# A change to a kernel

A Trainium2 kernel in raw Bass. Each change is traced through the code before it is run; then its result is given, and at the end why.

## The inputs

From the reference program:

~~~python
kernel_name = 'mk_cond_seq_d1_seqx_r2_45b632'
~~~

The reference program's inputs, by name, type and shape:

~~~text
x: float32 [2, 2048, 512]
cond_1024: float32 [2, 512]
L0_cond_Wqkv: float32 [512, 1536]
L0_cond_Wproj: float32 [512, 512]
L0_cond_bproj: float32 [512]
L0_cond_W1: float32 [512, 2048]
L0_cond_b1: float32 [2048]
L0_cond_W2: float32 [2048, 512]
L0_cond_b2: float32 [512]
L0_cond_g1: float32 [512]
L0_cond_be1: float32 [512]
L0_cond_g2: float32 [512]
L0_cond_be2: float32 [512]
L0_cond_Wada: float32 [512, 3072]
L0_cond_bada: float32 [3072]
~~~

## The kernel

This version passes the check below. Parts that the changes do not touch are left out, as marked.

~~~python
from contextlib import ExitStack
import concourse.bass as bass
from concourse import mybir
F32 = mybir.dt.float32
F32R = mybir.dt.float32r
BF16 = mybir.dt.bfloat16
ACT = mybir.ActivationFunctionType
ALU = mybir.AluOpType
AX = mybir.AxisListType
P = 128
BATCH, SEQ, D = 2, 2048, 512
HEADS, HD = 16, 32
HID = 4 * D
TOK = BATCH * SEQ
KT = D // P
HT = HID // P
CH = 512
NCH = TOK // CH
TT = CH // P
GH = P // HD
NG = BATCH * HEADS // GH
KEYT = SEQ // P
QC = SEQ // CH
SCALE = float(HD) ** -0.5
EPS = 1e-5
NEG = -1e30
LOWEST = -3e38
# ... lines 28 to 30 left out
def raw(ap):
    return ap.bitcast(F32)
def terms(a_hi, a_lo, b_hi, b_lo):
    return ((a_hi, b_hi), (a_lo, b_hi), (a_hi, b_lo))
def await_count(eng, carrier, sem, value):
    eng.wait_ge(sem, value)
    eng.sem_inc(carrier, 1)
class Common:
    def __init__(self, nc, ctx):
        def sb(name, shape, dt=F32):
            return ctx.enter_context(nc.sbuf_tensor(name, shape, dt))
        def dram(name, shape):
            return nc.dram_tensor(name, shape, F32, kind="Internal").ap()
        self.ident = sb("ident", [P, P])
# ... lines 45 to 47 left out
        self.ones = sb("ones", [P, P])
        self.vcol = sb("vcol", [P, V_ROWS])
        self.cond_t = sb("cond_t", [P, KT, BATCH])
        self.mod = sb("mod", [P, BATCH, 24])
        self.aff1 = sb("aff1", [P, BATCH, 2, KT])
        self.aff2 = sb("aff2", [P, BATCH, 2, KT])
# ... lines 54 to 60 stand in the diff
def wave(eng, body, pairs, last_differs=True):
    with eng.Fori(0, pairs - 1) as i:
        for u in range(2):
            body(2 * i + u, u, True)
    for u in range(2):
        body(2 * (pairs - 1) + u, u, u == 0)
def newton_rstd(nc, dve, link, ve, sd, r, t):
    link(nc.vector.reciprocal(r, sd))
    link(nc.vector.tensor_tensor(t, r, r, ALU.mult))
    link(nc.vector.tensor_tensor(t, t, ve, ALU.mult))
    link(nc.vector.tensor_scalar(t, t, -0.5, 1.5, ALU.mult, ALU.add))
    link(nc.vector.tensor_tensor(r, r, t, ALU.mult))
def phase_qkv(nc, K, x, cond, wada, bada, vecs, wqkv):
    with ExitStack() as ctx:
        def sb(name, shape, dt=F32):
            return ctx.enter_context(nc.sbuf_tensor(name, shape, dt))
        def pb(name, shape):
            return ctx.enter_context(nc.psum_tensor(name, shape, F32))
        def sem(name):
            return ctx.enter_context(nc.semaphore(name))
# ... lines 81 to 128 left out
        qk_stored = [sem(f"a_{n}_stored") for n in "qk"]
        v_stored = sem("a_v_stored")
        chain = sem("a_dve_chain")
        held = sem("a_wait_carrier")
        block = ctx.enter_context(nc.Block())
        @block.sync
        def _(sp):
            sp.dma_start(cnd[:, 0, :], cond).then_inc(v_loaded, 16)
            for at, v in vecs:
                n = v.shape[0] // P
                sp.dma_start(vrow[at:at + n, :], v.rearrange("(t p) -> t p", p=P)).then_inc(v_loaded, 16)
# ... lines 140 to 142 left out
            with nc.sync.Fori(0, NCH // 2) as i:
                for u in range(2):
                    n = 2 * i + u
                    await_count(sp, held, x_free, n + 1)
                    sp.dma_start(xs[:, u, :, :],
                                 x[bass.ds(n * CH, CH), :].rearrange("(t p) d -> p t d", p=P)).then_inc(x_loaded[u], 16)
        @block.gpsimd
        def _(pool):
            nc.gpsimd.memset(K.ident[:, :], 0.0).then_inc(c_ready, 1)
# ... lines 152 to 154 left out
            nc.gpsimd.memset(K.ones[:, :], 1.0).then_inc(c_ready, 1)
# ... lines 156 to 163 left out
        def _(act):
            act.wait_ge(v_loaded, 16 * (1 + len(vecs)))
            nc.scalar.activation(cnd[:, 1, :], cnd[:, 0, :], ACT.Exp, scale=-1.0).then_inc(silu_e, 1)
            act.wait_ge(w_loaded, 16 * KT)
            for t in range(KT):
                nc.scalar.activation(w_hi[:, t, :], w_raw[:, t, :], ACT.Copy).then_inc(w_hi_ready, 1)
# ... lines 170 to 172 left out
            def body(n, u, more):
                if more:
                    std(n + 1)
                for j in range(2 * KT):
                    act.wait_ge(acc_ready, NT * n + j + 1 + 1)
                    nc.scalar.activation(st_hi[:, j // KT, j % KT, :], acc[j % 4][:, :], ACT.Copy).then_inc(hi_ready, 1)
# ... lines 179 to 184 left out
                for half in range(2):
                    act.wait_ge(qk_stored[half], 32 * (n + 1))
                act.wait_ge(v_stored, 16 * (n + 1))
            def store_qk(n, half):
                act.wait_ge(acc_free, NT * n + KT * (half + 1) + 4)
                for part, st in enumerate((st_hi, st_lo)):
                    act.dma_start(K.qk[half, part, :, bass.ds(n * CH, CH)].rearrange("(t p) n -> p t n", p=P),
                                  raw(st[:, half, :, :])).then_inc(qk_stored[half], 16)
# ... lines 193 to 195 left out
        def _(dve):
# ... lines 197 to 204 left out
            nc.vector.tensor_tensor(cnd[:, 2, :], cnd[:, 1, :], cnd[:, 0, :], ALU.mult).then_inc(silu_r, 1)
# ... lines 206 to 218 left out
            for t in range(KT):
                dve.wait_ge(w_hi_ready, t + 1)
                nc.vector.tensor_tensor(w_lo[:, t, :], w_raw[:, t, :], raw(w_hi[:, t, :]), ALU.subtract).then_inc(w_split, 1)
            dve.sem_inc(x_free, 2)
            dve.sem_inc(tp_free, 2)
            dve.sem_inc(acc_free, 4)
            base = links[0]
            CHAINS = 7
            def norm(n, u):
                at = [0]
                def lk(ins):
                    at[0] += 1
                    ins.then_inc(chain, 1)
                    dve.wait_ge(chain, n * CHAINS + base + at[0])
# ... lines 233 to 236 left out
                dve.sem_inc(held, 1)
# ... lines 238 to 240 left out
                nc.vector.tensor_scalar(ve[:, :], mv[:, :, 1], EPS, None, ALU.add).then_inc(var_ready, 1)
# ... lines 242 to 244 left out
                for t in range(TT):
                    nc.vector.tensor_scalar(xn[:, t, :], xs[:, u, t, :], mv[:, t, 0:1], rstd[:, t:t + 1],
                                            ALU.subtract, ALU.mult).then_inc(xn_ready, 1)
                dve.wait_ge(xn_ready, TT * (n + 1))
                dve.sem_inc(x_free, 1)
            def modulate(n, u, t):
                b = n // (NCH // BATCH)
                dve.wait_ge(tp_ready, n * KT + t + 1 + 1)
                nc.vector.tensor_scalar(y32[:, t % 2, :], tp[t % 2][:, :], aff(b, 0, t), aff(b, 1, t),
                                        ALU.mult, ALU.add).then_inc(tp_free, 1)
# ... lines 255 to 257 left out
                nc.vector.tensor_tensor(xm_lo[:, u, t, :], y32[:, t % 2, :], raw(xm_hi[:, u, t, :]),
                                        ALU.subtract).then_inc(xm_ready, 1)
            def aff(b, which, t):
                if isinstance(b, int):
                    return K.aff1[:, b, which, t:t + 1]
                return K.aff1[:, bass.ds(b, 1), which, t:t + 1]
            def body(n, u, more):
                if more:
                    norm(n + 1, 1 - u)
                    dve.wait_ge(acc_ready, NT * n + 1)
                for j in range(NT):
                    if more and 0 <= j - AHEAD < KT:
                        modulate(n + 1, 1 - u, j - AHEAD)
                    if j < 2 * KT:
                        dve.wait_ge(hi_ready, 2 * KT * n + j + 1)
                        nc.vector.tensor_tensor(st_lo[:, j // KT, j % KT, :], acc[j % 4][:, :],
                                                raw(st_hi[:, j // KT, j % KT, :]), ALU.subtract).then_inc(acc_free, 1)
# ... lines 275 to 279 left out
                dve.sem_inc(v_ready, 1)
# ... lines 281 to 285 left out
        def _(pe):
            pe.wait_ge(c_ready, 9)
            pe.wait_ge(v_loaded, 16 * (1 + len(vecs)))
            nc.tensor.transpose(misc[:, 0:V_ROWS], vrow[:, :], K.ident[0:V_ROWS, 0:V_ROWS]).then_inc(small_pe, 1)
            pe.wait_ge(silu_r, 1)
            pe.wait_ge(small_dve, 1)
            for t in range(KT):
                ins = nc.tensor.transpose(misc[:, 64 + t * BATCH:64 + (t + 1) * BATCH], cnd[:, 2, t * P:(t + 1) * P],
                                          K.ident[0:BATCH, 0:BATCH])
# ... lines 295 to 302 left out
            pe.sem_inc(tp_ready, 1)
            pe.sem_inc(acc_ready, 1)
            def turn(n, t):
                pe.wait_ge(tp_free, n * KT + t + 1)
                if t == 0:
                    pe.wait_ge(xn_ready, TT * (n + 1))
                for s in range(TT):
                    ins = nc.tensor.transpose(tp[t % 2][:, s * P:(s + 1) * P], xn[:, s, t * P:(t + 1) * P], K.ident[:, :])
                ins.then_inc(tp_ready, 1)
            def body(n, u, more):
                pe.wait_ge(xm_ready, 2 * KT * (n + 1))
                for j in range(NT):
                    if more and 0 <= j - AHEAD < KT:
                        turn(n + 1, j - AHEAD)
                    pe.wait_ge(acc_free, NT * n + j + 1)
                    for t in range(KT):
                        if j < 2 * KT:
                            cols = slice(j * P, (j + 1) * P)
                            ops = terms(w_hi[:, t, cols], w_lo[:, t, cols], xm_hi[:, u, t, :], xm_lo[:, u, t, :])
                        else:
                            cols = slice((j - 2 * KT) * P, (j - 2 * KT + 1) * P)
                            ops = terms(xm_hi[:, u, t, cols], xm_lo[:, u, t, cols], w_hi[:, t, 2 * D:], w_lo[:, t, 2 * D:])
                        for k, (a, b) in enumerate(ops):
                            ins = nc.tensor.matmul(acc[j % 4][:, :], a, b, start=(t == 0 and k == 0),
                                                   stop=(t == KT - 1 and k == 2))
                    ins.then_inc(acc_ready, 1)
            for t in range(KT):
                turn(0, t)
            pe.wait_ge(w_split, KT)
# ... lines 332 to 375 stand in the diff
        def pb(name, shape):
            return ctx.enter_context(nc.psum_tensor(name, shape, F32))
        def sem(name):
# ... lines 379 to 401 stand in the diff
        m_ready = sem("b_m_ready")
        m_stored = sem("b_m_stored")
        mx_ready = sem("b_mx_ready")
        mx_free = sem("b_mx_free")
        mcol_ready = sem("b_mcol_ready")
        st_ready = sem("b_st_ready")
        exp_done = sem("b_exp_done")
        pv_done = sem("b_pv_done")
# ... lines 410 to 417 stand in the diff
        block = ctx.enter_context(nc.Block())
        def st_count(g, pairs):
            return 2 * L.NS * g + pairs + 1
        def exp_count(g, pairs):
            return 2 * L.NS * g + pairs + 2
        def pv_count(g, steps):
# ... lines 424 to 431 stand in the diff
                    body(2 * i + u, u, True)
            body(NG - 2, 0, True)
            body(NG - 1, 1, False)
        @block.sync
# ... lines 436 to 520 stand in the diff
            per_group(nc.sync, body)
        @block.gpsimd
        def _(pool):
# ... lines 524 to 622 stand in the diff
            pe.sem_inc(st_ready, 1)
# ... lines 624 to 708 stand in the diff
        def sb(name, shape, dt=F32):
            return ctx.enter_context(nc.sbuf_tensor(name, shape, dt))
        def pb(name, shape):
            return ctx.enter_context(nc.psum_tensor(name, shape, F32))
        def sem(name):
            return ctx.enter_context(nc.semaphore(name))
# ... lines 715 to 756 left out
        o_free = sem("p_o_free")
# ... lines 758 to 772 left out
        held = sem("c_wait_carrier")
        block = ctx.enter_context(nc.Block())
        @block.sync
        def _(sp):
            sp.dma_start(bias[:, :], bproj.rearrange("(a n) -> a n", a=1)).then_inc(w_loaded, 16)
            sp.dma_start(w_raw[:, :, :], wproj.rearrange("(t p) n -> p t n", p=P)).then_inc(w_loaded, 16)
            with nc.sync.Fori(0, NCH // 2) as i:
                for u in range(2):
                    n = 2 * i + u
                    b = n // (NCH // BATCH)
                    await_count(sp, held, o_free, n + 1)
                    sp.dma_start(o_in[:, u, :, :],
                                 K.o[bass.ds(b * KT, KT), :, bass.ds((n % (NCH // BATCH)) * CH, CH)].rearrange("g p n -> p g n")).then_inc(o_loaded[u], 16)
                    await_count(sp, held, x_free, n + 1)
                    sp.dma_start(xs[:, u, :, :],
                                 x[bass.ds(n * CH, CH), :].rearrange("(t p) d -> p t d", p=P)).then_inc(x_loaded[u], 16)
        @block.gpsimd
        def _(pool):
            pool.dma_start(ada[:, :, :], wada[:, M0 * P:M1 * P].rearrange("(t p) n -> p t n", p=P)).then_inc(ada_loaded, 16)
            def body(n, u):
                for t in range(KT):
# ... lines 794 to 796 left out
                    nc.gpsimd.tensor_tensor(o_lo[:, t, :], o_in[:, u, t, :], raw(o_hi[:, t, :]), ALU.subtract).then_inc(lo_ready, 1)
                pool.wait_ge(lo_ready, KT * (n + 1))
                pool.sem_inc(o_free, 1)
            pool.sem_inc(o_free, 2)
# ... lines 801 to 804 left out
        def _(act):
            act.wait_ge(w_loaded, 32)
            nc.scalar.activation(bias_hi[:, :], bias[:, :], ACT.Copy).then_inc(w_hi_ready, 1)
            nc.scalar.activation(w_hi[:, :, :], w_raw[:, :, :], ACT.Copy).then_inc(w_hi_ready, 1)
            def high(n, u):
                act.wait_ge(o_loaded[u], 16 * (n // 2) + 16)
                act.wait_ge(acc_ready, TT * n + 1)
                for t in range(KT):
                    nc.scalar.activation(o_hi[:, t, :], o_in[:, u, t, :], ACT.Copy).then_inc(hi_ready, 1)
            def body(n, u, more):
# ... lines 815 to 822 left out
                for hl, t in enumerate((xm_hi, xm_lo)):
                    act.dma_start(K.xm2[hl, :, bass.ds(n * CH, CH)].rearrange("(t p) n -> p t n", p=P),
                                  raw(t[:, :, :])).then_inc(xm_stored, 16)
                act.wait_ge(x2_stored[u], 16 * (n // 2) + 16)
                act.sem_inc(x_free, 1)
                act.wait_ge(xm_stored, 32 * (n + 1))
                act.sem_inc(xm_free, 1)
            act.sem_inc(x_free, 2)
            act.sem_inc(xm_free, 1)
# ... lines 832 to 834 left out
        def _(dve):
# ... lines 836 to 869 left out
            def body(n, u, more):
                at = [0]
# ... lines 872 to 913 left out
        def _(pe):
# ... lines 915 to 928 left out
            def project(n):
                for s in range(TT):
# ... lines 931 to 933 left out
                    cols = slice(s * P, (s + 1) * P)
# ... lines 935 to 952 left out
def phase_mlp(nc, K, w1, w2, b2, out):
    with ExitStack() as ctx:
        def sb(name, shape, dt=F32):
            return ctx.enter_context(nc.sbuf_tensor(name, shape, dt))
        def pb(name, shape):
            return ctx.enter_context(nc.psum_tensor(name, shape, F32))
        def sem(name):
            return ctx.enter_context(nc.semaphore(name))
# ... lines 961 to 996 left out
        held = sem("m_wait_carrier")
        block = ctx.enter_context(nc.Block())
        @block.sync
        def _(sp):
# ... lines 1001 to 1015 left out
        def _(pool):
            pass
        @block.scalar
        def _(act):
            act.wait_ge(b_loaded, 16)
            nc.scalar.activation(bias_hi[:, :], bias[:, :], ACT.Copy).then_inc(bias_ready, 1)
            for i in range(2 * NP):
                act.wait_ge(w_loaded, 16 * (i + 1))
                dst = (w1_hi if i % 2 == 0 else w2_hi)[:, i // 2, :, :]
# ... lines 1025 to 1035 left out
        def _(dve):
# ... lines 1037 to 1061 left out
        def _(pe):
# ... lines 1063 to 1065 left out
            def multiply(n, j):
# ... lines 1067 to 1072 left out
                for s in range(TT):
                    cols = slice(s * P, (s + 1) * P)
# ... lines 1075 to 1084 left out
            with nc.tensor.Fori(0, NCH) as n:
                pe.wait_ge(xm_loaded, 16 * (n + 1))
                for j in range(HT + LAG):
                    if j < HT:
                        pe.wait_ge(hid_free, HT * n + j + 1)
                        cols = slice((j % KT) * P, (j % KT + 1) * P)
# ... lines 1091 to 1103 left out
        K = Common(nc, ctx)
# ... lines 1105 to 1115 left out
def kernel(**inputs):
# ... lines 1117 to 1122 left out
    for name in _INS:
        a = _np.ascontiguousarray(inputs[name])
        arrays[f"in_{name}_dram"] = a
        args.append(nc.dram_tensor(f"in_{name}_dram", a.shape, _mybir.dt.from_np(a.dtype), kind="ExternalInput").ap())
    for i, (shape, dtype) in enumerate(_OUTS):
        dt = _mybir.dt.from_np(_np.dtype(dtype))
        args.append(nc.dram_tensor(f"out_{i}_dram", shape, dt, kind="ExternalOutput").ap())
# ... lines 1130 to 1132 left out
~~~

## The check

Each version is built for the chip and then run in the instruction-level simulator with its race detector on. The run must end, and the outputs must be finite and agree with the reference within bounds. A version can fail by a data race, a semaphore race, a deadlock, NaN or inf, wrong values, a read of memory that it has not written, or a refusal by the build. The simulator fills memory that was never written with NaN and refuses most reads of bytes that still belong to an earlier tile. The race detector takes semaphore waits and drains, with what follows from them, as order. Queue order serves between TensorE's matmuls and transposes, except in the row-tile case below; on another engine it does not order a compute instruction's write after an earlier compute instruction's read, whatever the distance. It also counts as data races, when nothing orders them, two engines on one PSUM bank and 32-partition quadrant, reads included; two matmuls from different row tiles of one tiling mode into one bank and quadrant; and two Pool instructions in which different Q7 cores both read or both write the same 16 partitions, the cores being counted from each operand's start partition. A wait on an engine's compute instruction covers its earlier compute instructions. Most reads of SBUF or PSUM bytes last written under another tensor's name are refused, padding included.

## Change 1, to the kernel above

~~~diff
--- before.py
+++ after.py
@@ -54,7 +54,7 @@
         self.gate = sb("gate", [P, 2, BATCH, D])
         self.qk = dram("qk_scratch", (2, 2, D, TOK))
         self.v = dram("v_scratch", (TOK, D))
-        self.m = dram("m_scratch", (NG, 2, GH * KEYT, P))
+        self.m = dram("m_scratch", (QC, 2, GH * CH))
         self.o = dram("o_scratch", (NG, P, SEQ))
         self.x2 = dram("x2_scratch", (TOK, D))
         self.xm2 = dram("xm2_scratch", (2, D, TOK))
@@ -332,44 +332,74 @@
             wave(nc.tensor, body, NCH // 2)
 class Plan:
     def __init__(self):
-        self.steps = [(c, kt) for c in range(QC) for kt in range((c + 1) * TT)]
+        self.order = list(range(QC))[::-1]
+        self.steps = [(pos, kt) for pos, c in enumerate(self.order) for kt in range((c + 1) * TT)]
         self.NS = len(self.steps)
-        self.first = [self.steps.index((c, 0)) for c in range(QC)]
-        self.last = [self.steps.index((c, (c + 1) * TT - 1)) for c in range(QC)]
-        self.jobs = [(h, qt, kc, min(CH, (qt + 1) * P - kc * CH))
-                     for h in range(GH) for qt in range(KEYT) for kc in range(qt // TT + 1)]
-        self.NJ = len(self.jobs)
-        self.JOBS = self.NJ + 2
-        self.adds, done = [], 0
+        self.last = [self.steps.index((pos, (c + 1) * TT - 1)) for pos, c in enumerate(self.order)]
+        LATER = 3
+        self.batch = [[(pos, h, t, kc, min(CH, (c * TT + t + 1) * P - kc * CH))
+                       for kc in range(c + 1)[::-1] for h in range(GH) for t in range(TT)]
+                      for pos, c in enumerate(self.order)]
+        self.opening = self.batch[0] + [0]
+        self.items = []
+        for pos in (*range(1, QC), 0):
+            start = len(self.items)
+            self.items += self.batch[pos]
+            if pos != 1:
+                self.items.insert(start + LATER, (pos or QC) - 1)
+        self.items.append(0)
+        self.NI = len(self.items)
+        DIRECT = 4
+        self.adds, self.opens, done, held = [], set(), 0, None
         self.released = []
-        for s, (c, kt) in enumerate(self.steps):
-            if c >= 1 and kt >= 2:
+        for s, (pos, kt) in enumerate(self.steps):
+            if self.direct(s, DIRECT):
+                self.released.append(done)
+                continue
+            if kt == 1:
+                self.released.append(done + 1)
+            else:
                 done += 1
                 self.adds.append(s)
-            self.released.append(done + 1 if c >= 1 and kt == 1 else done)
+                self.released.append(done)
         self.NA = done
-        weight = [CH - max(0, kt - c * TT) * P for c, kt in self.steps]
-        FROM, TO = 2, self.NS - 4
+        weight = [self.width(s) for s in range(self.NS)]
+        FROM, TO = 1, self.NS - 4
         span = sum(weight[FROM:TO])
-        cost = sum(w + 64 for *_, w in self.jobs)
-        self.jobs_at, at, spent, passed = [[] for _ in self.steps], 0, 0, 0
+        price = [P if isinstance(it, int) else it[4] + 64 for it in self.items]
+        total, spent, at, passed = sum(price), 0, 0, 0
+        self.items_at = [[] for _ in self.steps]
         for s in range(FROM, TO):
             passed += weight[s]
-            while at < self.NJ and (spent + (self.jobs[at][3] + 64) / 2) * span <= passed * cost:
-                self.jobs_at[s].append(at)
-                spent += self.jobs[at][3] + 64
+            while at < self.NI - 1 and (spent + price[at] / 2) * span <= passed * total:
+                self.items_at[s].append(at)
+                spent += price[at]
                 at += 1
-        while at < self.NJ:
-            self.jobs_at[TO - 1].append(at)
-            at += 1
-        self.turns_at = TO + 1
+        self.items_at[TO - 1] += range(at, self.NI - 1)
+        self.items_at[TO + 1].append(self.NI - 1)
+    def direct(self, s, every=4):
+        pos, kt = self.steps[s]
+        return pos == QC - 1 or kt % every == 0
     def mid(self, s):
-        c, kt = self.steps[s]
-        return max(0, kt - c * TT) * P
+        pos, kt = self.steps[s]
+        return max(0, kt - self.order[pos] * TT) * P
+    def width(self, s):
+        return CH - self.mid(s)
+    def stream(self, s, more):
+        if s >= self.NS:
+            return []
+        return [i for i in self.items_at[s] if more or self.group(0, i) == 0]
+    def group(self, g, i):
+        it = self.items[i]
+        return g + (1 if (it if isinstance(it, int) else it[0]) == 0 else 0)
+    def through(self, pos):
+        return self.items.index(self.batch[pos][-1]) + 1
 def phase_attention(nc, K):
     L = Plan()
     ROWS, MROWS = 3 * HD, 3 * HD + 2
     BUF = 4
+    INV = 4
+    MROW = GH * TT
     with ExitStack() as ctx:
         def sb(name, shape, dt=F32):
             return ctx.enter_context(nc.sbuf_tensor(name, shape, dt))
@@ -379,23 +409,22 @@
             return ctx.enter_context(nc.semaphore(name))
         k_st = sb("k_st", [P, 2, GH, SEQ], F32R)
         q_st = sb("q_st", [P, 2, GH, CH], F32R)
-        qx_st = sb("qx_st", [P, 2, SEQ], F32R)
+        qx_st = sb("qx_st", [P, 2, GH, CH], F32R)
         v_sb = sb("v_sb", [P, 2, KEYT, P])
         prob = sb("prob", [P, BUF, GH, CH])
         psum_k = sb("psum_k", [P, 2, GH, CH])
-        rinv = sb("rinv", [P, CH])
+        o_raw = sb("o_raw", [P, 2, 2, CH])
         o_sb = sb("o_sb", [P, 2, CH])
-        part = sb("part", [P, GH, KEYT, QC])
-        mcol = sb("mcol", [P, GH * KEYT])
-        m_hi = sb("m_hi", [GH * KEYT // 2, 2, P], F32R)
-        m_lo = sb("m_lo", [GH * KEYT // 2, 2, P], F32R)
+        part = sb("part", [P, 2, MROW, QC])
+        mcol = sb("mcol", [P, 2, MROW])
+        m_hi = sb("m_hi", [MROW, 2, P], F32R)
+        m_lo = sb("m_lo", [MROW, 2, P], F32R)
         st = [pb(f"st{i}", [P, 2, CH]) for i in range(2)]
         mx = [pb(f"mx{i}", [P, CH]) for i in range(2)]
         o_ps = pb("o_ps", [P, CH])
         r_ps = pb("r_ps", [P, CH])
         ones_ready = sem("b_ones_ready")
-        part_ready = sem("b_part_ready")
-        k_loaded = [[sem(f"b_k_loaded{u}{h}") for h in range(GH)] for u in range(2)]
+        k_loaded = [[sem(f"b_k_loaded{u}{kc}") for kc in range(QC)] for u in range(2)]
         v_loaded = [sem(f"b_v_loaded{u}") for u in range(2)]
         q_loaded = [sem(f"b_q_loaded{u}") for u in range(2)]
         qx_loaded = [sem(f"b_qx_loaded{u}") for u in range(2)]
@@ -410,8 +439,9 @@
         pool_added = sem("b_pool_added")
         dve_added = sem("b_dve_added")
         o_ready = sem("b_o_ready")
-        o_free = sem("b_o_free")
-        rinv_ready = sem("b_rinv_ready")
+        o_copied = sem("b_o_copied")
+        inverted = sem("b_inverted")
+        o_done = sem("b_o_done")
         o_stored = [sem(f"b_o_stored{u}") for u in range(2)]
         o_sb_free = sem("b_o_sb_free")
         held = sem("b_wait_carrier")
@@ -424,8 +454,12 @@
             return L.NS * g + steps + BUF
         def add_count(g, n):
             return L.NA * g + n + L.NA
-        def o_reuse(g, c):
-            return QC * g + 1 + (2 if c == 3 else 0)
+        def item_count(g, n):
+            return len(L.opening) + L.NI * g + n
+        def slot(i):
+            return (len(L.opening) + i) % 2
+        def o_reuse(g, pos):
+            return QC * g + 1 + (1 if pos == 2 else 0)
         def per_group(eng, body):
             with eng.Fori(0, NG // 2 - 1) as i:
                 for u in range(2):
@@ -436,85 +470,84 @@
         def _(sp):
             def place(g):
                 return g // (HEADS // GH), g % (HEADS // GH)
-            def load_k(g, u, h):
+            def load_k(g, u, kc):
                 b, gg = place(g)
+                cols = slice(kc * CH, (kc + 1) * CH)
                 for row, hl in enumerate((0, 1, 0)):
-                    sp.dma_start(raw(k_st[row * HD:(row + 1) * HD, u, h, :]),
-                                 K.qk[1, hl, bass.ds(gg * P + h * HD, HD), bass.ds(b * SEQ, SEQ)]).then_inc(k_loaded[u][h], 16)
-            def load_qx(g, h):
+                    sp.dma_start(raw(k_st[row * HD:(row + 1) * HD, u, :, cols]),
+                                 K.qk[1, hl, bass.ds(gg * P, P), bass.ds(b * SEQ + kc * CH, CH)]
+                                 .rearrange("(h r) n -> r h n", r=HD)).then_inc(k_loaded[u][kc], 16)
+            def load_queries(g, pos, dst, loaded):
                 b, gg = place(g)
                 for row, hl in enumerate((0, 0, 1)):
-                    sp.dma_start(raw(qx_st[row * HD:(row + 1) * HD, h % 2, :]),
-                                 K.qk[0, hl, bass.ds(gg * P + h * HD, HD), bass.ds(b * SEQ, SEQ)]).then_inc(qx_loaded[h % 2], 16)
+                    sp.dma_start(raw(dst[row * HD:(row + 1) * HD, pos % 2, :, :]),
+                                 K.qk[0, hl, bass.ds(gg * P, P), bass.ds(b * SEQ + L.order[pos] * CH, CH)]
+                                 .rearrange("(h r) n -> r h n", r=HD)).then_inc(loaded[pos % 2], 16)
+            def load_qx(g, pos):
+                load_queries(g, pos, qx_st, qx_loaded)
             def load_v(g, u):
                 b, gg = place(g)
                 sp.dma_start(v_sb[:, u, :, :],
                              K.v[bass.ds(b * SEQ, SEQ), bass.ds(gg * P, P)].rearrange("(t p) d -> p t d", p=P)).then_inc(v_loaded[u], 16)
-            def load_q(g, c):
-                b, gg = place(g)
-                for row, hl in enumerate((0, 0, 1)):
-                    sp.dma_start(raw(q_st[row * HD:(row + 1) * HD, c % 2, :, :]),
-                                 K.qk[0, hl, bass.ds(gg * P, P), bass.ds(b * SEQ + c * CH, CH)]
-                                 .rearrange("(h r) n -> r h n", r=HD)).then_inc(q_loaded[c % 2], 16)
-                m = K.m[g, :, :, :] if isinstance(g, int) else K.m[bass.ds(g, 1), :, :, :].rearrange("g a r n -> (g a) r n")
-                sp.dma_start(raw(q_st[ROWS:MROWS, c % 2, :, :]),
-                             m.rearrange("a (h c t) n -> a h c (t n)", h=GH, c=QC)[:, :, c, :]).then_inc(q_loaded[c % 2], 16)
-            def store_m(g):
-                await_count(sp, held, m_ready, 4 * (g + 1))
-                for half in range(2):
-                    rows = slice(half * GH * KEYT // 2, (half + 1) * GH * KEYT // 2)
-                    for hl, t in enumerate((m_hi, m_lo)):
-                        dst = K.m[g, hl, rows, :] if isinstance(g, int) else K.m[bass.ds(g, 1), hl, rows, :].rearrange("g r n -> (g r) n")
-                        sp.dma_start(dst, raw(t[:, half, :])).then_inc(m_stored, 16)
-                await_count(sp, held, m_stored, 64 * (g + 1))
-            def store_o(g, c):
-                await_count(sp, held, rinv_ready, 2 * (QC * g + c + 1))
-                dst = K.o[g, :, c * CH:(c + 1) * CH] if isinstance(g, int) else \
-                    K.o[bass.ds(g, 1), :, c * CH:(c + 1) * CH].rearrange("g r n -> (g r) n")
-                sp.dma_start(dst, o_sb[:, c % 2, :]).then_inc(o_stored[c % 2], 16)
-            def stored_o(g, c):
-                await_count(sp, held, o_stored[c % 2], 16 * (2 * g + c // 2 + 1))
+            def store_m_load_q(g, pos):
+                load_queries(g, pos, q_st, q_loaded)
+                await_count(sp, held, m_ready, 2 * (QC * g + pos + 1))
+                for hl, t in enumerate((m_hi, m_lo)):
+                    sp.dma_start(K.m[pos, hl, :].rearrange("(r n) -> r n", n=P), raw(t[:, pos % 2, :])).then_inc(m_stored, 16)
+                await_count(sp, held, m_stored, 32 * (QC * g + pos + 1) + 64)
+                sp.dma_start(raw(q_st[ROWS:MROWS, pos % 2, :, :]),
+                             K.m[pos, :, :].rearrange("a (h n) -> a h n", h=GH)).then_inc(q_loaded[pos % 2], 16)
+            def jobs_done(g, pos):
+                await_count(sp, held, mx_ready, item_count(g, L.through(pos)))
+            def steps_done(g, pos):
+                await_count(sp, held, st_ready, st_count(g, 2 * (L.last[pos] + 1)))
+            def store_o(g, pos):
+                await_count(sp, held, o_done, QC * g + pos + 1 + 2)
+                c = L.order[pos]
+                sp.dma_start(K.o[bass.ds(g, 1), :, c * CH:(c + 1) * CH].rearrange("g r n -> (g r) n"),
+                             o_sb[:, pos % 2, :]).then_inc(o_stored[pos % 2], 16)
+            def stored_o(g, pos):
+                await_count(sp, held, o_stored[pos % 2], 16 * (2 * g + pos // 2 + 1))
                 sp.sem_inc(o_sb_free, 1)
-            for h in range(GH):
-                load_k(0, 0, h)
-                if h < 2:
-                    load_qx(0, h)
+            sp.sem_inc(m_stored, 64)
+            load_qx(0, 0)
+            for kc in range(QC)[::-1]:
+                load_k(0, 0, kc)
+            load_qx(0, 1)
             load_v(0, 0)
-            for h in range(2, GH):
-                await_count(sp, held, mx_ready, (h - 1) * L.NJ // GH)
-                load_qx(0, h)
-            store_m(0)
-            load_q(0, 0)
+            await_count(sp, held, mx_ready, len(L.batch[0]))
+            load_qx(0, 2)
+            store_m_load_q(0, 0)
             def body(g, u, more):
-                await_count(sp, held, st_ready, st_count(g, 0))
-                load_q(g, 1)
                 if more:
-                    for h in range(2):
-                        load_qx(g + 1, h)
-                        load_k(g + 1, 1 - u, h)
-                    for h in range(2, GH):
-                        load_k(g + 1, 1 - u, h)
+                    await_count(sp, held, st_ready, st_count(g, 0))
+                    for kc in range(QC)[::-1]:
+                        load_k(g + 1, 1 - u, kc)
                     await_count(sp, held, pv_done, pv_count(g, 0))
                     load_v(g + 1, 1 - u)
-                await_count(sp, held, st_ready, st_count(g, 2 * (L.last[0] + 1)))
-                load_q(g, 2)
+                jobs_done(g, 1)
+                load_qx(g, 3)
+                store_m_load_q(g, 1)
+                jobs_done(g, 2)
+                if more:
+                    load_qx(g + 1, 0)
+                steps_done(g, 0)
+                store_m_load_q(g, 2)
                 store_o(g, 0)
-                await_count(sp, held, st_ready, st_count(g, 2 * (L.last[1] + 1)))
-                load_q(g, 3)
+                jobs_done(g, 3)
+                if more:
+                    load_qx(g + 1, 1)
                 stored_o(g, 0)
-                if more:
-                    await_count(sp, held, mx_ready, L.JOBS * (g + 1) + L.NJ // GH)
-                    load_qx(g + 1, 2)
+                steps_done(g, 1)
+                store_m_load_q(g, 3)
                 store_o(g, 1)
                 if more:
-                    await_count(sp, held, mx_ready, L.JOBS * (g + 1) + 2 * L.NJ // GH)
-                    load_qx(g + 1, 3)
+                    jobs_done(g, 0)
+                    load_qx(g + 1, 2)
+                    steps_done(g, 2)
+                    store_m_load_q(g + 1, 0)
                 stored_o(g, 1)
                 store_o(g, 2)
-                if more:
-                    store_m(g + 1)
-                    await_count(sp, held, st_ready, st_count(g, 2 * (L.last[2] + 1)))
-                    load_q(g + 1, 0)
                 stored_o(g, 2)
                 store_o(g, 3)
                 stored_o(g, 3)
@@ -524,99 +557,118 @@
             nc.gpsimd.memset(raw(k_st[ROWS:MROWS, :, :, :]), 1.0).then_inc(ones_ready, 1)
             pool.sem_inc(pool_added, L.NA)
             def body(g, u, more):
-                n = 0
-                for s in L.adds:
-                    c, kt = L.steps[s]
+                for n, s in enumerate(L.adds):
+                    pos, kt = L.steps[s]
                     m = L.mid(s)
-                    n += 1
-                    dst = psum_k[:, c % 2, 0:GH - 1, m:]
+                    dst = psum_k[:, pos % 2, 0:GH - 1, m:]
                     pool.wait_ge(exp_done, exp_count(g, 2 * s + 2))
                     if kt == 2:
-                        pool.wait_ge(o_ready, o_reuse(g, c))
+                        pool.wait_ge(o_ready, o_reuse(g, pos))
                         src = prob[:, (s - 1) % BUF, 0:GH - 1, m:]
                     else:
-                        pool.wait_ge(pool_added, add_count(g, n - 1))
+                        pool.wait_ge(pool_added, add_count(g, n))
                         src = dst
                     nc.gpsimd.tensor_tensor(dst, src, prob[:, s % BUF, 0:GH - 1, m:], ALU.add).then_inc(pool_added, 1)
             per_group(nc.gpsimd, body)
         @block.scalar
         def _(act):
             act.sem_inc(exp_done, 2)
+            act.sem_inc(o_done, 2)
+            act.sem_inc(o_copied, 1)
+            def exps(g, s):
+                m = L.mid(s)
+                act.wait_ge(pv_done, pv_count(g, s + 1 - BUF))
+                n = L.released[s - BUF] if s >= BUF else L.released[s - BUF] - L.NA
+                act.wait_ge(pool_added, add_count(g, n))
+                act.wait_ge(dve_added, add_count(g, n))
+                for p in range(2):
+                    act.wait_ge(st_ready, st_count(g, 2 * s + p + 1))
+                    nc.scalar.activation(prob[:, s % BUF, 2 * p:2 * p + 2, m:], st[p][:, :, m:], ACT.Exp,
+                                         scale=SCALE).then_inc(exp_done, 1)
+            def copy(g, pos):
+                act.wait_ge(pv_done, pv_count(g, L.last[pos] + 1))
+                act.wait_ge(o_done, QC * g + pos + 1)
+                nc.scalar.activation(o_raw[:, pos % 2, 0, :], o_ps[:, :], ACT.Copy).then_inc(o_copied, 1)
+                act.wait_ge(o_ready, QC * g + pos + 1 + 1)
+                nc.scalar.activation(o_raw[:, pos % 2, 1, :], r_ps[:, :], ACT.Copy).then_inc(o_copied, 1)
             def body(g, u, more):
-                for s in range(L.NS):
-                    m = L.mid(s)
-                    for p in range(2):
-                        if p == 0:
-                            act.wait_ge(pv_done, pv_count(g, s + 1 - BUF))
-                            n = L.released[s - BUF] if s >= BUF else L.released[s - BUF] - L.NA
-                            act.wait_ge(pool_added, add_count(g, n))
-                            act.wait_ge(dve_added, add_count(g, n))
-                        act.wait_ge(st_ready, st_count(g, 2 * s + p + 1))
-                        nc.scalar.activation(prob[:, s % BUF, 2 * p:2 * p + 2, m:], st[p][:, :, m:], ACT.Exp,
-                                             scale=SCALE).then_inc(exp_done, 1)
+                for s in range(1, L.NS + 1):
+                    if s < L.NS:
+                        exps(g, s)
+                    elif more:
+                        exps(g + 1, 0)
+                    if s - 1 in L.last:
+                        copy(g, L.last.index(s - 1))
+            exps(0, 0)
             per_group(nc.scalar, body)
         @block.vector
         def _(dve):
             dve.sem_inc(dve_added, L.NA)
             dve.sem_inc(mx_free, 2)
-            dve.sem_inc(o_free, 1)
-            nc.vector.memset(part[:, :, :, :], LOWEST).then_inc(part_ready, 1)
-            dve.wait_ge(part_ready, 1)
-            def job(g, j):
-                h, qt, kc, w = L.jobs[j]
-                dve.wait_ge(mx_ready, L.JOBS * g + j + 1)
-                nc.vector.tensor_reduce(part[:, h, qt, kc:kc + 1], mx[j % 2][:, 0:w], AX.X, ALU.max).then_inc(mx_free, 1)
-            def turns(g):
-                dve.wait_ge(mx_free, L.JOBS * g + L.NJ + 2)
-                nc.vector.tensor_reduce(mcol[:, :], part[:, :, :, :].rearrange("p h q k -> p (h q) k"),
-                                        AX.X, ALU.max).then_inc(mcol_ready, 1)
-                for half in range(2):
-                    j = L.NJ + half
-                    dve.wait_ge(mx_ready, L.JOBS * g + j + 1)
-                    m = mx[j % 2][0:GH * KEYT // 2, 0:P]
-                    nc.vector.tensor_scalar(m_hi[:, half, :], m, -1.0, None, ALU.mult).then_inc(m_ready, 1)
-                    dve.wait_ge(m_ready, 4 * g + 2 * half + 1)
-                    nc.vector.scalar_tensor_tensor(out=m_lo[:, half, :], in0=m, scalar=-1.0, in1=raw(m_hi[:, half, :]),
-                                                   op0=ALU.mult, op1=ALU.subtract).then_inc(m_ready, 1)
-                    dve.wait_ge(m_ready, 4 * g + 2 * half + 2)
-                    dve.sem_inc(mx_free, 1)
-            def finish(g, c):
-                dve.wait_ge(o_ready, QC * g + c + 1 + 1)
-                nc.vector.reciprocal(rinv[:, :], r_ps[:, :]).then_inc(rinv_ready, 1)
-                dve.wait_ge(rinv_ready, 2 * (QC * g + c) + 1)
-                dve.wait_ge(o_sb_free, QC * g + c + 1)
-                nc.vector.tensor_tensor(o_sb[:, c % 2, :], o_ps[:, :], rinv[:, :], ALU.mult).then_inc(rinv_ready, 1)
-                dve.wait_ge(rinv_ready, 2 * (QC * g + c) + 2)
-                dve.sem_inc(o_free, 1)
+            def item(g, pre, it, bank):
+                if isinstance(it, int):
+                    return turn(g, pre, it, bank)
+                pos, h, t, kc, w = it
+                dve.wait_ge(mx_ready, pre + 1)
+                nc.vector.tensor_reduce(part[:, pos % 2, h * TT + t, kc:kc + 1], mx[bank][:, 0:w], AX.X, ALU.max).then_inc(mx_free, 1)
+                if it is L.batch[pos][-1]:
+                    dve.wait_ge(mx_free, pre + 1 + 2)
+                    nc.vector.tensor_reduce(mcol[:, pos % 2, :], part[:, pos % 2, :, 0:L.order[pos] + 1],
+                                            AX.X, ALU.max).then_inc(mcol_ready, 1)
+            def turn(g, pre, pos, bank):
+                n = QC * g + pos
+                dve.wait_ge(mx_ready, pre + 1)
+                dve.wait_ge(m_stored, 32 * n + 32)
+                m = mx[bank][0:MROW, 0:P]
+                nc.vector.tensor_scalar(m_hi[:, pos % 2, :], m, -1.0, None, ALU.mult).then_inc(m_ready, 1)
+                dve.wait_ge(m_ready, 2 * n + 1)
+                nc.vector.scalar_tensor_tensor(out=m_lo[:, pos % 2, :], in0=m, scalar=-1.0, in1=raw(m_hi[:, pos % 2, :]),
+                                               op0=ALU.mult, op1=ALU.subtract).then_inc(m_ready, 1)
+                dve.wait_ge(m_ready, 2 * n + 2)
+                dve.sem_inc(mx_free, 1)
+            def invert(g, pos, j):
+                r = o_raw[:, pos % 2, 1, j * CH // INV:(j + 1) * CH // INV]
+                dve.wait_ge(o_copied, 2 * (QC * g + pos) + 2 + 1)
+                nc.vector.reciprocal(r, r).then_inc(inverted, 1)
+            def finish(g, pos):
+                dve.wait_ge(inverted, INV * (QC * g + pos + 1))
+                dve.wait_ge(o_sb_free, QC * g + pos + 1)
+                nc.vector.tensor_tensor(o_sb[:, pos % 2, :], o_raw[:, pos % 2, 0, :], o_raw[:, pos % 2, 1, :],
+                                        ALU.mult).then_inc(o_done, 1)
             def add(g, s):
-                c, kt = L.steps[s]
                 if s not in L.adds:
                     return
-                m, n = L.mid(s), L.adds.index(s) + 1
-                dst = psum_k[:, c % 2, GH - 1, m:]
+                pos, kt = L.steps[s]
+                m, n = L.mid(s), L.adds.index(s)
+                dst = psum_k[:, pos % 2, GH - 1, m:]
                 dve.wait_ge(exp_done, exp_count(g, 2 * s + 2))
                 if kt == 2:
-                    dve.wait_ge(o_ready, o_reuse(g, c))
+                    dve.wait_ge(o_ready, o_reuse(g, pos))
                     src = prob[:, (s - 1) % BUF, GH - 1, m:]
                 else:
-                    dve.wait_ge(dve_added, add_count(g, n - 1))
+                    dve.wait_ge(dve_added, add_count(g, n))
                     src = dst
                 nc.vector.tensor_tensor(dst, src, prob[:, s % BUF, GH - 1, m:], ALU.add).then_inc(dve_added, 1)
             def body(g, u, more):
-                for s in range(L.NS + 2):
-                    if s - 2 in L.last:
-                        finish(g, L.last.index(s - 2))
-                    if more and s < L.NS:
-                        for j in L.jobs_at[s]:
-                            job(g + 1, j)
-                        if s == L.turns_at:
-                            turns(g + 1)
-                    if 1 <= s <= L.NS:
-                        add(g, s - 1)
+                for s in range(1, L.NS + 2):
+                    for pos in range(QC - 1):
+                        j = s - 2 - L.last[pos]
+                        if 0 <= j < INV:
+                            invert(g, pos, j)
+                        if j == INV:
+                            finish(g, pos)
+                    items = L.stream(s, more)
+                    for i in items[:2]:
+                        item(L.group(g, i), item_count(g, i), L.items[i], slot(i))
+                    add(g, s - 1)
+                    for i in items[2:]:
+                        item(L.group(g, i), item_count(g, i), L.items[i], slot(i))
+                for j in range(INV):
+                    invert(g, QC - 1, j)
+                finish(g, QC - 1)
             dve.sem_inc(o_sb_free, 2)
-            for j in range(L.NJ):
-                job(0, j)
-            turns(0)
+            for j, it in enumerate(L.opening):
+                item(0, j, it, j % 2)
             per_group(nc.vector, body)
         @block.tensor
         def _(pe):
@@ -624,85 +676,90 @@
             pe.sem_inc(pv_done, BUF)
             pe.sem_inc(o_ready, 1)
             pe.wait_ge(ones_ready, 1)
-            def job(g, u, j):
-                h, qt, kc, w = L.jobs[j]
-                if j % (L.NJ // GH) == 0:
-                    pe.wait_ge(k_loaded[u][h], 48 * (g // 2 + 1))
-                    pe.wait_ge(qx_loaded[h % 2], 48 * (2 * g + h // 2 + 1))
-                pe.wait_ge(mx_free, L.JOBS * g + j + 1)
-                out = mx[j % 2]
-                diagonal = (qt + 1) * P <= (kc + 1) * CH
-                ins = nc.tensor.matmul(out[:, 0:w], qx_st[0:ROWS, h % 2, qt * P:(qt + 1) * P],
+            def item(g, u, pre, it, bank):
+                pe.wait_ge(mx_free, pre + 1)
+                out = mx[bank]
+                if isinstance(it, int):
+                    pe.wait_ge(mcol_ready, QC * g + it + 1)
+                    nc.tensor.transpose(out[0:MROW, 0:P], mcol[:, it % 2, :], K.ident[:, :]).then_inc(mx_ready, 1)
+                    return
+                pos, h, t, kc, w = it
+                if it is L.batch[pos][0]:
+                    pe.wait_ge(qx_loaded[pos % 2], 48 * (2 * g + pos // 2 + 1))
+                if pos == 0 and h == t == 0:
+                    pe.wait_ge(k_loaded[u][kc], 48 * (g // 2 + 1))
+                diagonal = kc == L.order[pos]
+                ins = nc.tensor.matmul(out[:, 0:w], qx_st[0:ROWS, pos % 2, h, t * P:(t + 1) * P],
                                        k_st[0:ROWS, u, h, kc * CH:kc * CH + w], start=True, stop=not diagonal)
                 if diagonal:
                     ins = nc.tensor.matmul(out[:, w - P:w], K.ident_bf[:, :], K.mask_qk[:, :], start=False, stop=True)
                 ins.then_inc(mx_ready, 1)
-            def turns(g):
-                pe.wait_ge(mcol_ready, g + 1)
-                for half in range(2):
-                    j = L.NJ + half
-                    pe.wait_ge(mx_free, L.JOBS * g + j + 1)
-                    nc.tensor.transpose(mx[j % 2][0:GH * KEYT // 2, 0:P], mcol[:, half * GH * KEYT // 2:(half + 1) * GH * KEYT // 2],
-                                        K.ident[:, :]).then_inc(mx_ready, 1)
-            def scores(g, u, s):
-                c, kt = L.steps[s]
+            def stream_item(g, u, i):
+                mine = L.group(0, i) == 0
+                item(L.group(g, i), u if mine else 1 - u, item_count(g, i), L.items[i], slot(i))
+            def scores(g, u, s, between=lambda p: None):
+                pos, kt = L.steps[s]
                 m = L.mid(s)
+                masked = kt >= L.order[pos] * TT
                 if kt == 0:
-                    pe.wait_ge(q_loaded[c % 2], 64 * (2 * g + c // 2 + 1))
+                    pe.wait_ge(q_loaded[pos % 2], 64 * (2 * g + pos // 2 + 1))
                 for p in range(2):
                     pe.wait_ge(exp_done, exp_count(g, 2 * s + p - 1))
                     for h in (2 * p, 2 * p + 1):
                         out = st[p][:, h % 2, :]
                         ins = nc.tensor.matmul(out[:, m:], k_st[0:MROWS, u, h, kt * P:(kt + 1) * P],
-                                               q_st[0:MROWS, c % 2, h, m:], start=True, stop=kt < c * TT)
-                        if kt >= c * TT:
+                                               q_st[0:MROWS, pos % 2, h, m:], start=True, stop=not masked)
+                        if masked:
                             ins = nc.tensor.matmul(out[:, m:m + P], K.ident_bf[:, :], K.mask_kq[:, :], start=False, stop=True)
                     ins.then_inc(st_ready, 1)
+                    between(p)
             def product(g, u, s):
-                c, kt = L.steps[s]
+                pos, kt = L.steps[s]
                 m = L.mid(s)
-                end = s == L.last[c]
+                end = s == L.last[pos]
                 if s == 0:
                     pe.wait_ge(v_loaded[u], 16 * (g // 2 + 1))
                 if kt == 0:
-                    pe.wait_ge(o_free, QC * g + c + 1)
+                    pe.wait_ge(o_copied, 2 * (QC * g + pos) + 1)
                 pe.wait_ge(exp_done, exp_count(g, 2 * s + 2))
                 for h in range(GH):
                     rows = slice(h * HD, (h + 1) * HD)
                     ins = nc.tensor.matmul(o_ps[rows, m:], v_sb[:, u, kt, rows], prob[:, s % BUF, h, m:],
                                            start=(kt == 0), stop=end)
-                if c == 0 or kt == 0:
+                if L.direct(s):
                     for h in range(GH):
                         ins = nc.tensor.matmul(r_ps[h * HD:(h + 1) * HD, m:], K.ones[:, 0:HD], prob[:, s % BUF, h, m:],
                                                start=(kt == 0), stop=end)
                 ins.then_inc(pv_done, 1)
-                if end and c == 0:
+                if end and pos == QC - 1:
                     pe.wait_ge(pv_done, pv_count(g, s + 1))
                     pe.sem_inc(o_ready, 1)
-            def total(g, c):
-                n = L.adds.index(L.last[c]) + 1
+            def total(g, pos):
+                n = L.adds.index(L.last[pos]) + 1
                 pe.wait_ge(pool_added, add_count(g, n))
                 pe.wait_ge(dve_added, add_count(g, n))
                 for h in range(GH):
-                    ins = nc.tensor.matmul(r_ps[h * HD:(h + 1) * HD, :], K.ones[:, 0:HD], psum_k[:, c % 2, h, :],
+                    ins = nc.tensor.matmul(r_ps[h * HD:(h + 1) * HD, :], K.ones[:, 0:HD], psum_k[:, pos % 2, h, :],
                                            start=False, stop=True)
                 ins.then_inc(o_ready, 1)
             def body(g, u, more):
-                for s in range(L.NS + 2):
-                    if s - 2 in L.last[1:]:
+                for s in range(1, L.NS + 1):
+                    if s - 2 in L.last[:-1]:
                         total(g, L.last.index(s - 2))
+                    items = L.stream(s, more)
+                    def between(p):
+                        for i in items[p:p + 1]:
+                            stream_item(g, u, i)
                     if s < L.NS:
-                        scores(g, u, s)
-                        if more:
-                            for j in L.jobs_at[s]:
-                                job(g + 1, 1 - u, j)
-                            if s == L.turns_at:
-                                turns(g + 1)
-                    if 1 <= s <= L.NS:
-                        product(g, u, s - 1)
-            for j in range(L.NJ):
-                job(0, 0, j)
-            turns(0)
+                        scores(g, u, s, between)
+                    elif more:
+                        scores(g + 1, 1 - u, 0)
+                    product(g, u, s - 1)
+                    for i in items[2:]:
+                        stream_item(g, u, i)
+            for j, it in enumerate(L.opening):
+                item(0, 0, j, it, j % 2)
+            scores(0, 0, 0)
             per_group(nc.tensor, body)
 def phase_project(nc, K, x, wada, wproj, bproj):
     with ExitStack() as ctx:
~~~

### Trace

1. Hunks in order.
- `self.m` becomes `(QC, 2, GH * CH)`, one DRAM slot per position, reused by every group.
- `Plan`: `order` = [3,2,1,0]; it adds `batch`, `opening`, `items`, `items_at`, `direct`, `stream`, `group` and `through`.
- Buffers: `qx_st` per position, `o_raw` in place of `rinv`, two-slot `part` and `mcol`, `m_hi`/`m_lo` of 16 rows. Semaphores: `o_copied`, `inverted` and `o_done` arrive; `part_ready`, `o_free` and `rinv_ready` go.
- SP: loads by position, `store_m_load_q`, `jobs_done`, `steps_done`, new `store_o` waits.
- Pool: `o_reuse` and `add_count(g, n)`.
- ACT: `exps` one step ahead, and `copy` of `o_ps` and `r_ps`.
- DVE: `item`, `turn`, `invert`, `finish`, `add`.
- PE: `item`, `stream_item`, `scores` with `between`, `product`, `total`.

2. The plan in numbers. Steps number 16+12+8+4, so `NS` = 40 and `last` = [15,27,35,39]. Batches hold 64, 48, 32 and 16 jobs. `opening` has 65 items. `items`: batch 1 at 0..47; batch 2 starts at 48, with turn 1 inserted at 51; batch 3 starts at 81, with turn 2 at 84; batch 0 starts at 98, with `(0 or 4) - 1` = 3 inserted at 98+3 = 101; turn 0 is appended at 163. `NI` = 164, which is even, so `slot(i)` = (65+i)%2 alternates correctly across groups and after the opening's last bank 0.

3. Space. The phase's SBUF tensors per partition: 65536 + 16384 + 16384 + 16384 + 32768 + 16384 + 8192 + 4096 + 512 + 128 + 2048 = 178816 bytes. `gate` adds 8192, and the small common tensors a few KiB. That is well below about 208 KiB. PSUM is 4 + 2 + 1 + 1 = 8 banks, unchanged.

4. Are unwritten `part` columns read now that the memset is gone? The reduce takes `0:L.order[pos] + 1`, and each batch writes all `kc in range(c+1)` for every h and t. For pos 3 it is column 0 alone. Each read has a writer. `mx_free >= pre + 1 + 2` is reached only when item `pre` itself has completed.

5. Can batch pos+2 overwrite `part` under the `mcol` reduce? Turn pos lies between: PE waits `mcol_ready`, transposes, and DVE waits `mx_ready, pre + 1`. For pos 1, turn at 51 precedes batch 3 at 81. That chain orders the write.

6. `m_hi` reuse. With 64 initial counts, store n-2 complete gives 32(n-1)+64 = 32n+32, exactly `dve.wait_ge(m_stored, 32 * n + 32)`. SP awaits `32 * (n + 1) + 64` before its load. For `K.m[pos]`, the previous group's load was seen by PE through `q_loaded` 64 per use, and SP waits on later PE increments (`jobs_done`, `steps_done`) before the next store. Ordered.

7. Query loads. `q_st` slot 0 for pos 2 follows `steps_done(g, 0)`; slot 1 for pos 3 follows `steps_done(g, 1)`; group g+1 pos 0 follows `steps_done(g, 2)`. `qx_st` pos 3 follows `jobs_done(g, 1)`, and the next group's pos 0 follows `jobs_done(g, 2)`. Each matches the last reader of its slot.

8. Sums. Direct steps have kt%4 == 0 or pos 3; adds number 11+8+5 = 24. The ends kt 15, 11 and 7 are adds, so `L.adds.index(L.last[pos])` exists. kt 1 releases at `done + 1`, the kt 2 add that reads it. `psum_k` slot 0 at pos 2 waits for o_ready 4g+2, which is total(g,0). `total` of pos 0 runs at s = 17, before product(16) restarts `r_ps`, which itself waits `o_copied` 2(4g+1)+1: both copies of pos 0.

9. Output. `copy` waits `o_done` n+1, which with 2 initial counts means finish n-2 is over. `invert` waits `2n + 3`, both copies; `finish` waits 4(n+1) inversions. For pos 2 finish falls at s = 35+2+4 = 41, the last trip of `range(1, L.NS + 2)`. Closed by that bound.

10. Middle trips with more=True. No item is skipped, so before item `pre` the count of `mx_free` can climb to 2 + pre, and PE asks `pre + 1`: the item two back. By the price formula, turn 1 falls near s = 10 (needed at 16), turn 2 near 18 (needed at 28), turn 3 near 20 (needed at 36). The groups up to NG-2 move on.

11. Last group, g = NG-1 = 7, `body(NG - 1, 1, False)`. `stream` keeps only items with `self.group(0, i) == 0`. Items 98, 99 and 100 are batch 0 tuples, so `group` gives 1 and they are dropped. Item 101 is the integer 3; `group(0, 101)` is 0, so it stays. Does the count allow for the three dropped ones?

12. `item_count(7, 101)` = 65 + 1148 + 101 = 1314, so PE runs `pe.wait_ge(mx_free, 1315)`. Increments available: `dve.sem_inc(mx_free, 2)`, 65 for the opening, 7·164 = 1148 for groups 0..6 (the stream of body g covers items 164g..164g+163), and 98 for items 0..97 of this group. The total is 2+65+1148+98 = 1313. No other printed line increments `mx_free`.

13. Could DVE supply two more? It drops the same items 98..100 and comes to turn 3 with `dve.wait_ge(mx_ready, 1315)`, while `mx_ready` stands at 1311 and only PE raises it. `turn` increments `mx_free` only after that wait. PE waits for DVE and DVE for PE. ACT then starves on `st_ready`, and SP stops at `jobs_done(g, 3)`: `through(3)` is 98 (last batch 3 job at 97), needing 1311, which is met, so SP stops later, at `store_o` or `steps_done`.

14. Is item 101 really issued? It lies in `items_at` near s = 20, below TO = 36, and both `between` and `items[2:]` issue whatever `stream` returns. PE passes all items through the same `item` wait. Nothing bypasses it.

15. Weighing. Buffer reuse, PSUM banks and sums closed on their lines. One fault stands and is certain on every schedule: in the last group the three skipped batch 0 items before turn 3 leave `mx_free` at 1313 against 1315. Earlier groups are expected to run clean, and the run should then stop with PE and DVE waiting on each other.

Verdict before the run: it deadlocks (chance of passing: 4 in 100).

### Result

The version deadlocked.

~~~text
DeadlockException: Deadlock detected!
simulate(): machine quiescent with 6 timeline(s) still parked — deadlock:
  Core 0: DVE waits for PE, PE waits for DVE.
  The program has branches, so an instruction said to be still to come may never run.
  Core 0: DVE is stuck at I-7857 (EventSemaphore, just before kernel.py:623): b_mx_ready (Sem145) is 1311 and must be >= 1315. PE I-12715 (Matmult, kernel.py:684) would add 1, but comes 1 instruction after I-12714, where PE is stuck.
  Core 0: PE is stuck at I-12714 (EventSemaphore, just before kernel.py:684): b_mx_free (Sem146) is 1313 and must be >= 1315. DVE I-7862 (EventSemaphore, just before kernel.py:651) would add 1, but comes 3 instructions after I-7857, where DVE is stuck.
  Core 0: SP is stuck at I-2655 (EventSemaphore, just before kernel.py:507): b_o_done (Sem156) is 30 and must be >= 31. DVE I-7868 (TensorTensor, kernel.py:636) would add 1, but comes 7 instructions after I-7857, where DVE is stuck; 3 more instructions would add to it.
  Core 0: PL is stuck at I-3163 (EventSemaphore, just before kernel.py:571): b_exp_done (Sem149) is 603 and must be >= 606. ACT I-4892 (Activation, kernel.py:586) would add 1, but ACT is stuck at it; 38 more instructions would add to it.
  Core 0: ACT is stuck at I-4892 (Activation, kernel.py:586): b_st_ready (Sem148) is 602 and must be >= 603. PE I-12718 (Matmult, kernel.py:710) would add 1, but comes 3 instructions after I-12714, where PE is stuck; 38 more instructions would add to it.
~~~

## Trying a fix

Step 12 already found this fault. Its 1313 against 1315 is PE's line on `b_mx_free`, and step 13's 1311 against 1315 is DVE's line on `b_mx_ready`. Turn 3 must stand before every batch 0 job, so that the last group drops only a tail of `items`.

~~~diff
--- before.py
+++ after.py
@@ -347,5 +347,5 @@
             self.items += self.batch[pos]
             if pos != 1:
-                self.items.insert(start + LATER, (pos or QC) - 1)
+                self.items.insert(start + (LATER if pos else 0), (pos or QC) - 1)
         self.items.append(0)
         self.NI = len(self.items)
~~~

Turn 3 becomes item 98. In group 7 PE then asks `mx_free` for 1312 with 1313 available, and DVE asks `mx_ready` for 1312, which that transpose supplies. `NI` stays 164, so the banks still alternate. PE now waits for `mcol` right behind batch 3, as turn 0 already does behind batch 0. `through(3)` stays 98. The remaining risk is a fault in the last group's tail that the deadlock hid. Chance of passing: 89 in 100.

The patched version passed the check.

The run confirms that turn 3 as item 98 cures the deadlock and that no other fault stops the check; a chip run was not made. It gives up three batch 0 jobs between batch 3 and turn 3. The forecast's "as turn 0 already does behind batch 0" holds in the order of `items`, but among PE's instructions it holds for `opening` only: in the stream, turn 0 stands in `items_at[TO + 1]`, step 37, while batch 0 ends by step 35.

## Why change 1 failed

The rule comes from the code: DVE's wait on `mx_ready` for `pre + 1`, which `item_count` numbers by position, is reachable only if every earlier item is issued. PE's wait on `mx_free` for `pre + 1` has one item to spare through the 2 initial counts, but three were dropped. With these counts, a filter on the last group may drop nothing ahead of a kept item. In the kernel before the change, one `if more` covered both the jobs and the turns of the next group, so nothing was skipped before a kept item. The unreachable waits are in the program itself, so a chip would hang too (not run).

The trace in hindsight. Steps 11 to 13 decided it and hold in what the verdict rests on. One side remark in step 13 is false: it has SP pass `jobs_done(g, 3)` and stop later. SP stops at its wait on `b_o_done` for 31, which is `store_o(7, 0)` (28 + 0 + 1 + 2), and `body` has that call before `jobs_done(g, 3)`. The verdict does not rest on this. `b_st_ready` at 602 = 560 + 1 + 41 places the stop after the first score pair of step 20, as step 14 estimated. The pass of the patched version supports the closed checks on buffers and sums in the simulator only.

To carry over. When a work stream is reordered and its last group filters items out while waits still use positional counts, check that each dropped item lies after every kept one; otherwise recount the first kept wait behind a dropped item.
